# A change to a kernel

A Trainium2 kernel in raw Bass. Each change is traced through the code before it is run; then its result is given, and at the end why.

## The inputs

From the reference program:

~~~python
kernel_name = 'mk_decoder_postln_d1_seqx_r8_5469e0'
~~~

The reference program's inputs, by name, type and shape:

~~~text
x: float32 [16, 64, 512]
ctx_4096: float32 [16, 64, 512]
L0_attn_Wq: float32 [512, 512]
L0_attn_Wk: float32 [512, 128]
L0_attn_Wv: float32 [512, 128]
L0_attn_Wo: float32 [512, 512]
L0_xattn_Wq: float32 [512, 64]
L0_xattn_Wkv: float32 [1024, 64]
L0_xattn_Wout: float32 [64, 512]
L0_xattn_b_out: float32 [64]
L0_xattn_g: float32 [1, 64, 1]
L0_ffn_gate_w: float32 [16, 512]
L0_ffn_bias: float32 [16]
L0_ffn_Wg: float32 [16, 256, 512]
L0_ffn_Wu: float32 [16, 256, 512]
L0_ffn_Wd: float32 [16, 512, 256]
L0_ffn_Sg: float32 [256, 512]
L0_ffn_Su: float32 [256, 512]
L0_ffn_Sd: float32 [512, 256]
~~~

## The kernel

This version passes the check below. Parts that the changes do not touch are left out, as marked.

~~~python
from contextlib import ExitStack
import concourse.bass as bass
import concourse.mybir as mybir
import numpy as np
F32, F16, BF16, U32 = mybir.dt.float32, mybir.dt.float16, mybir.dt.bfloat16, mybir.dt.uint32
ALU = mybir.AluOpType
ACT = mybir.ActivationFunctionType
AX = mybir.AxisListType
B, S, H = 16, 64, 512
PAIRS = B // 2
HC = H // 128
NHQ, NHKV, D = 32, 8, 16
REP = NHQ // NHKV
NKV = NHKV * D
XH, XD = 8, 64
E, TOPK, I = 16, 4, 256
EPS = 1e-5
WS = 64.0
NEG = -1e30
LANES, SUBS = 96, 2
# ... lines 21 to 28 left out
def due(count):
    return not isinstance(count, int) or count > 0
def decoder_layer(nc, d):
    ctx = ExitStack()
    with ctx:
        def sb(name, shape, dt=F32):
            return ctx.enter_context(nc.sbuf_tensor(name, shape, dt))
        pairs_stack = ExitStack()
        def sb_pairs(name, shape, dt=F32):
            return pairs_stack.enter_context(nc.sbuf_tensor(name, shape, dt))
        def sem(name):
            return ctx.enter_context(nc.semaphore(name))
        ident = sb("ident", [128, 128])
# ... lines 42 to 45 left out
        xf_l = sb("xf_l", [128, PAIRS, HC, 128], F16)
        score = sb("score", [128, PAIRS, E])
# ... lines 48 to 54 stand in the diff
        wqkv_h = sb_pairs("wqkv_h", [128, HC, 768], F16)
        wqkv_l = sb_pairs("wqkv_l", [128, HC, 768], F16)
        wo = sb_pairs("wo", [128, REP, H])
# ... lines 58 to 72 left out
        x_st = sb_pairs("x_st", [128, H])
# ... lines 74 to 76 left out
        qk_cos = sb_pairs("qk_cos", [128, NHQ + NHKV, 2, 8])
# ... lines 78 to 88 stand in the diff
        st1 = sb_pairs("st1", [128, 6])
# ... lines 90 to 99 left out
        k_e = sb_pairs("k_e", [128, 2, H])
# ... lines 101 to 104 left out
        qsum = sb_pairs("qsum", [128, 8, XH])
# ... lines 106 to 113 stand in the diff
        oc = sb_pairs("oc", [128, H])
# ... lines 115 to 121 left out
        x2_st = sb_pairs("x2_st", [128, H])
# ... lines 123 to 142 stand in the diff
        s_kx, s_kxs, s_m, s_krec, s_mts = (sem(n) for n in ("s_kx", "s_kxs", "s_m", "s_krec", "s_mts"))
        s_qmm, s_qmax, s_qsub, s_qexp, s_qsum, s_qrec = (sem(n) for n in ("s_qmm", "s_qmax", "s_qsub", "s_qexp", "s_qsum", "s_qrec"))
        s_qnorm, s_qtr, s_xq = (sem(n) for n in ("s_qnorm", "s_qtr", "s_xq"))
        s_fin, s_oc, s_osq, s_var, s_vln, s_rst = (sem(n) for n in ("s_fin", "s_oc", "s_osq", "s_var", "s_vln", "s_rst"))
        s_ln2, s_rs2, s_x2st, s_x2t, s_xfh, s_xfl, s_gate, s_score = (
            sem(n) for n in ("s_ln2", "s_rs2", "s_x2st", "s_x2t", "s_xfh", "s_xfl", "s_gate", "s_score"))
        s_y2 = sem("s_y2")
        s_zero, s_ldsh, s_x2w = sem("s_zero"), sem("s_ldsh"), sem("s_x2w")
        s_out = [sem(f"s_out{i}") for i in range(4)]
# ... lines 152 to 158 stand in the diff
            iteration(1, True, True, True)
# ... lines 160 to 166 left out
        def q_runs(j, u, lag, keys, prev):
            return keys if u - 2 - lag >= 0 else prev
        def k_tile(j, u):
            return (j, u - 1) if u >= 1 else (j - 1, 7)
# ... lines 171 to 177 stand in the diff
            @block.sync
            def _(sp):
# ... lines 180 to 183 left out
                def load_x(j):
                    if due(4 * j - 3):
                        sp.wait_ge(s_ln1, 4 * j - 3)
                    sp.dma_start(x_st[:], d["x"][bass.ds(j, 1)].rearrange("o p h -> (o p) h")).then_inc(s_ld_x, 16)
# ... lines 188 to 232 left out
            def _(pe):
                def qkv(j):
                    pe.wait_ge(s_xh, j + 1)
                    pe.wait_ge(s_xl, j + 1)
                    if due(j):
                        pe.wait_ge(s_ot, j)
                    if due(4 * j - 3):
                        pe.wait_ge(s_ln1, 4 * j - 3)
                    parts = [(xt_h, wqkv_h), (xt_h, wqkv_l), (xt_l, wqkv_h)]
                    for lo, n in ((0, 512), (512, 256)):
                        for i, (x, w) in enumerate(parts):
                            for c in range(HC):
                                mm = pe.matmul(pa[:, lo:lo + n], x[:, c, :], w[:, c, lo:lo + n],
                                               start=(i == 0 and c == 0), stop=(i == 2 and c == HC - 1))
                    mm.then_inc(s_qkv, 1)
# ... lines 248 to 298 stand in the diff
                    pe.wait_ge(s_wraw, 16 * len(RAW))
                    for h in range(XH):
                        for b in range(2):
                            mm = pe.matmul(pf[64 * b:64 * b + 64, 64 * h:64 * h + 64], wv_in[:, h, :], wout_in[:, h, :],
                                           start=True, stop=True)
                    mm.then_inc(s_setp, 1)
                def attention(j):
                    pe.wait_ge(s_wl, 2)
                    qkv(j)
                    setup()
# ... lines 309 to 318 stand in the diff
                    pe.wait_ge(s_seta, SETA)
                def k_product(j, u):
# ... lines 321 to 324 left out
                        pe.wait_ge(s_kexp, 8 * j + u)
# ... lines 326 to 337 stand in the diff
                    pe.wait_ge(s_ld_ct, 16 * (j + 1))
# ... lines 339 to 352 left out
                def q_product(j, u):
# ... lines 354 to 357 left out
                        pe.wait_ge(s_qsub, 8 * j + u)
# ... lines 359 to 370 stand in the diff
                    pe.wait_ge(s_xq, 8 * j + 8)
                    for t in range(4):
                        for b in range(2):
                            mm = pe.matmul(pf[64 * b:64 * b + 64, :], m_t[:, t, b, :], x_q[:, b, t, :],
                                           start=(t == 0), stop=(t == 3))
                    mm.then_inc(s_fin, 1)
                def variance(j):
                    pe.wait_ge(s_osq, j + 1)
                    pe.matmul(pf[:], onesbd[:], osq[:], start=True, stop=True).then_inc(s_var, 1)
# ... lines 380 to 394 left out
                def iteration(j, attend, keys, prev):
                    for u in range(8):
# ... lines 397 to 409 stand in the diff
                            if u == 0:
# ... lines 411 to 434 stand in the diff
                                turn_x2(j - 1)
                            if u == 7:
                                gate(j - 1)
                        if attend and u == 7:
# ... lines 439 to 441 left out
            def _(act):
                def split_x(j):
# ... lines 444 to 446 left out
                    act.activation(xt_h[:], xt_st[:], ACT.Copy).then_inc(s_xh, 1)
                def values(j):
                    act.wait_ge(s_rope, 4 * j + 3)
                    if due(j):
                        act.wait_ge(s_pv, j)
                    for b in range(2):
                        for g in range(2):
                            act.activation(vbd[64 * g:64 * g + 64, b, :, g, :],
                                           pa[64 * b:64 * b + 64, 640:768].rearrange("p (a g d) -> p a g d", a=4, g=2)[:, :, g, :],
# ... lines 456 to 483 stand in the diff
                    act.wait_ge(s_rs1, 2 * j + 1)
                    act.activation(rstd1[:], ln1[:], ACT.Exp, scale=-0.5).then_inc(s_rs1, 1)
                def split_c(j, b):
# ... lines 487 to 489 left out
                    act.activation(cs[64 * b:64 * b + 64, b, :], ctx_st[64 * b:64 * b + 64, :], ACT.Copy).then_inc(s_ch, 1)
                def split_x1(j, b):
                    act.wait_ge(s_ln1, 4 * j + 4)
# ... lines 493 to 507 left out
                def k_out(j, u):
                    b, dt = u // 4, u % 4
                    act.wait_ge(s_ktr, 8 * j + u + 1)
                    if u == 0:
# ... lines 512 to 518 stand in the diff
                        act.wait_ge(s_m, j)
                    act.activation(kx[:], pf[:], ACT.Copy).then_inc(s_kxs, 1)
                def q_exp(j, u):
                    act.wait_ge(s_qsub, 8 * j + u + 1)
                    act.activation(q_e[:, u % 2, :], q_e[:, u % 2, :], ACT.Exp, scale=1 / WS).then_inc(s_qexp, 1)
                def q_tout(j, u):
                    b, nt = u // 4, u % 4
                    act.wait_ge(s_qtr, 8 * j + u + 1)
                    if u == 0:
# ... lines 528 to 534 stand in the diff
                        act.wait_ge(s_ln2, 4 * j - 3)
                    act.activation(oc[:], pf[:], ACT.Identity, bias=bc[:]).then_inc(s_oc, 1)
                    act.wait_ge(s_oc, j + 1)
                    act.activation(osq[:], oc[:], ACT.Square).then_inc(s_osq, 1)
                def root_o(j):
                    act.wait_ge(s_var, j + 1)
                    act.activation(ort[:], pf[:], ACT.Ln, bias=eps[:]).then_inc(s_vln, 1)
                    act.wait_ge(s_vln, j + 1)
                    act.activation(ort[:], ort[:], ACT.Exp, scale=-0.5).then_inc(s_rst, 1)
                def root2(j):
                    act.wait_ge(s_ln2, 4 * j + 3)
                    act.activation(ln2[:], mv2[:, 1:2], ACT.Ln, bias=eps[:]).then_inc(s_rs2, 1)
# ... lines 547 to 551 left out
                def score_out(j):
                    act.wait_ge(s_gate, j + 1)
                    act.activation(score[:, bass.ds(j, 1), :].rearrange("p o e -> p (o e)"), pf[:, 0:E], ACT.Copy,
                                   scale=-1 / WS).then_inc(s_score, 1)
                def setup():
                    act.wait_ge(s_wraw, 16 * len(RAW))
                    act.activation(xwq_h[:], xw_in[:, 0, :], ACT.Copy, scale=WS).then_inc(s_seta, 1)
                    act.activation(xwk_h[:], xw_in[:, 1, :], ACT.Copy, scale=-1.0).then_inc(s_seta, 1)
                    act.activation(gw_h[:], gw_in[:], ACT.Copy, scale=WS).then_inc(s_seta, 1)
                def attention(j):
                    split_x(j)
                    setup()
# ... lines 564 to 574 stand in the diff
                    split_x1(j, 0)
                    split_x1(j, 1)
                    act.wait_ge(s_setv, SETV)
                def iteration(j, attend, keys, prev):
                    for u in range(8):
                        qj, qu = q_tile(j, u, 0)
# ... lines 581 to 588 stand in the diff
                            k_out(*k_tile(j, u))
                        if prev:
# ... lines 591 to 613 left out
                        if attend:
                            if u == 1:
# ... lines 616 to 630 stand in the diff
                    act.activation(wqkv_h[:, c:c + 2, :], w_in[:, c:c + 2, :], ACT.Copy, scale=WS).then_inc(s_wh, 1)
                walk(act, attention, iteration)
            @block.vector
            def _(dve):
                def rotate(j):
                    dve.wait_ge(s_qkv, j + 1)
                    if due(j):
                        dve.wait_ge(s_qkt, j)
                    qk = pa[:, 0:H + NKV].rearrange("p (a b c) -> p a b c", b=2, c=8)
                    n = NHQ + NHKV
                    dve.tensor_tensor(qk_cos[:].rearrange("p a b c -> p a (b c)"), qk.rearrange("p a b c -> p a (b c)"),
                                      rope[:, 0, :].unsqueeze(1).to_broadcast([128, n, 16]), ALU.mult).then_inc(s_rope, 1)
                    for half in range(2):
                        dve.tensor_tensor(qk_sin[:, :, half, :], qk[:, :, 1 - half, :],
                                          rope[:, 1, 8 * half:8 * half + 8].unsqueeze(1).to_broadcast([128, n, 8]),
                                          ALU.mult).then_inc(s_rope, 1)
                    dve.wait_ge(s_rope, 4 * j + 3)
# ... lines 648 to 678 stand in the diff
                    dve.memset(pause[:], 0.0)
                    dve.bn_aggr(mv1[:], st1[:]).then_inc(s_ln1, 1)
                def norm1(j):
                    dve.wait_ge(s_rs1, 2 * j + 2)
                    dve.tensor_scalar(xres[:, bass.ds(j, 1), :].rearrange("p o h -> p (o h)"), y1[:], mv1[:, 0:1], rstd1[:],
                                      ALU.subtract, ALU.mult).then_inc(s_ln1, 1)
                def k_max(j, u):
# ... lines 686 to 688 left out
                    dve.tensor_reduce(kmx[:, u:u + 1], pk[:, 0:512], AX.X, ALU.min).then_inc(s_kmax, 1)
# ... lines 690 to 740 left out
                def setup():
                    dve.wait_ge(s_const, 16 * len(CONSTS))
                    dve.tensor_copy(mask_q[:], mask_q_in).then_inc(s_setv, 1)
                    dve.tensor_copy(mask_k[:], mask_k_in).then_inc(s_setv, 1)
                    dve.wait_ge(s_wraw, 16 * len(RAW))
                    dve.tensor_reduce(bmean[:], xvec[:, 2:2 + XD], AX.X, ALU.add).then_inc(s_setv, 1)
                    dve.wait_ge(s_seta, SETA)
                    for raw, hi, lo in ((xw_in[:, 0, :], xwq_h[:], xwq_l[:]), (gw_in[:], gw_h[:], gw_l[:])):
                        dve.scalar_tensor_tensor(lo, raw, WS, hi, ALU.mult, ALU.subtract).then_inc(s_setv, 1)
                    dve.scalar_tensor_tensor(xwk_l[:], xw_in[:, 1, :], -1.0, xwk_h[:], ALU.mult, ALU.subtract).then_inc(s_setv, 1)
                def setup_values():
# ... lines 752 to 760 stand in the diff
                                          pmean[rows, :].unsqueeze(2).to_broadcast([64, XH, XD]), ALU.subtract).then_inc(s_setv, 1)
                def attention(j):
                    setup()
                    rotate(j)
# ... lines 765 to 774 stand in the diff
                    for u in range(8):
                        qj, qu = q_tile(j, u, 0)
                        tj, tu = q_tile(j, u, 1)
                        if u == 0 and prev:
# ... lines 779 to 796 left out
                        if attend:
                            if u == 1:
                                rotate(j + 1)
# ... lines 800 to 817 stand in the diff
                                             ALU.mult, ALU.subtract).then_inc(s_wl, 1)
# ... lines 819 to 828 stand in the diff
                    pool.tensor_tensor(q, q, qrec[:, u, :].unsqueeze(2).to_broadcast([128, XH, XD]),
                                       ALU.mult).then_inc(s_qnorm, 1)
# ... lines 831 to 840 left out
                def split_c(j, b):
# ... lines 842 to 844 left out
                    pool.tensor_tensor(cs[64 - 64 * b:128 - 64 * b, b, :], ctx_st[64 * b:64 * b + 64, :],
                                       cs[64 * b:64 * b + 64, b, :], ALU.subtract).then_inc(s_cl, 1)
                def split_x1(j, b):
# ... lines 848 to 850 left out
                    pool.tensor_tensor(xs[64 - 64 * b:128 - 64 * b, b, :],
                                       xres[64 * b:64 * b + 64, bass.ds(j, 1), :].rearrange("p o h -> p (o h)"),
# ... lines 853 to 861 stand in the diff
                    pool.wait_ge(s_cl, 2 * j + 2)
# ... lines 863 to 866 left out
                def iteration(j, attend, keys, prev):
                    for u in range(8):
                        tj, tu = q_tile(j, u, 1)
# ... lines 870 to 881 left out
                        if keys and prev:
# ... lines 883 to 886 left out
                                split_c(j, 1)
# ... lines 888 to 895 stand in the diff
                                split_c(j + 1, 0)
                        if prev and u == 7:
# ... lines 898 to 903 stand in the diff
        z = sb("z", [128, 2, I])
# ... lines 905 to 921 left out
        ones = sb("ones", [128, 128], F16)
        sel = sb("sel", [128, PAIRS, E], F16)
        mask = sb("mask", [128, PAIRS, TOPK, E])
        top = sb("top", [128, PAIRS, 8])
# ... lines 926 to 945 left out
        earlier = sb("earlier", [128, E, E])
# ... lines 947 to 974 left out
        PIECES = [(0, GUC // 2), (GUC // 2, GUC)]
# ... lines 976 to 982 left out
        with nc.Block() as block:
# ... lines 984 to 1034 left out
            def _(pe):
                def shared(tiles):
                    first, behind = tiles[0], tiles[-1] + 1
# ... lines 1038 to 1146 left out
            def _(act):
# ... lines 1148 to 1152 left out
                def shared(tiles):
                    first, behind = tiles[0], tiles[-1] + 1
# ... lines 1155 to 1170 left out
                def split_gu(s, piece):
                    lo, hi = PIECES[piece]
# ... lines 1173 to 1252 left out
            def _(dve):
# ... lines 1254 to 1358 left out
                def split_gu(s, piece):
                    lo, hi = PIECES[piece]
                    dve.scalar_tensor_tensor(w_l[:, s, lo:hi], gu_raw[:, s, lo:hi], WS, w_h[:, s, lo:hi],
                                             ALU.mult, ALU.subtract).then_inc(s_gul, 1)
                def split_x(h, sub):
                    hi = xg_h[:, h, :, LANES * sub:LANES * sub + LANES]
# ... lines 1365 to 1457 left out
def layouts(i):
# ... lines 1459 to 1462 left out
    wo = i["L0_attn_Wo"].reshape(NHKV, REP, D, H).transpose(1, 0, 2, 3).reshape(REP, 128, H)
# ... lines 1464 to 1468 left out
    ang = (np.arange(S, dtype=np.float32)[:, None] * inv[None, :]).astype(np.float32)
    cos, sin = np.cos(ang) / np.float32(WS), np.sin(ang) / np.float32(WS)
    rope = np.stack([np.concatenate([cos, cos], 1), np.concatenate([-sin, sin], 1)], 1)
    q = np.arange(S)
# ... lines 1473 to 1478 stand in the diff
    gu, down = gu.reshape(E + 1, 128, -1), down.reshape(E + 1, 128, -1)
    return {
        "wgu": c(gu[1:].reshape(E * 128, -1)), "wdn": c(down[1:].reshape(E * 128, -1)), "wsh": c(np.concatenate([gu[0], down[0]], 1)),
        "tri": np.triu(np.ones((128, 128), np.float16), 1),
# ... lines 1483 to 1488 left out
        "xw": c(np.stack([dup(i["L0_xattn_Wq"].T), dup(xwkv[:H].T)], 1)),
        "wv": c(xwkv[H:].reshape(XH, XD, XD).transpose(1, 0, 2)),
        "wout": c(i["L0_xattn_Wout"].T.reshape(XH, XD, XD).transpose(1, 0, 2)),
        "xvec": c(np.concatenate([dup(b[:, None]), dup(g[:, None]), np.broadcast_to(b, (128, XD))], 1)),
# ... lines 1493 to 1499 stand in the diff
def kernel(**inputs):
    import concourse.bacc as bacc
    from concourse.bass_utils import run_bass_kernel_spmd
    arrays = {f"{n}_dram": a for n, a in layouts({n: np.asarray(a) for n, a in inputs.items()}).items()}
# ... lines 1504 to 1509 left out
~~~

## The check

Each version is built for the chip and then run in the instruction-level simulator with its race detector on. The run must end, and the outputs must be finite and agree with the reference within bounds. A version can fail by a data race, a semaphore race, a deadlock, NaN or inf, wrong values, a read of memory that it has not written, or a refusal by the build. The simulator fills memory that was never written with NaN and refuses most reads of bytes that still belong to an earlier tile.

## Change 1, to the kernel above

~~~diff
--- before.py
+++ after.py
@@ -48,7 +48,11 @@
         sh_raw_t = sb("sh_raw", [128, WEXP])
         before = sb("before", [128, E, E])
         rope = sb_pairs("rope", [128, 2, 16])
-        kmask = sb_pairs("kmask", [128, NHKV])
+        kmask = sb_pairs("kmask", [128, 2])
+        ones_gd = sb_pairs("ones_gd", [128, 2 * D])
+        identb = sb_pairs("identb", [128, 128], BF16)
+        pick_g = sb_pairs("pick_g", [128, 4, 128], BF16)
+        bias_t = sb_pairs("bias_t", [128, 512], BF16)
         mask_q = sb_pairs("mask_q", [128, 128], BF16)
         mask_k = sb_pairs("mask_k", [128, NHKV, S], BF16)
         onesbd = sb_pairs("onesbd", [128, 128])
@@ -78,11 +82,10 @@
         qk_sin = sb_pairs("qk_sin", [128, NHQ + NHKV, 2, 8])
         vbd = sb_pairs("vbd", [128, 2, 4, 2, D])
         q_t = sb_pairs("q_t", [128, 2, REP, S])
-        kbd = sb_pairs("kbd", [128, 2, NHKV, S])
-        prob = sb_pairs("prob", [128, 2, 16, S])
-        amax = sb_pairs("amax", [128, 2, 16])
-        asum = sb_pairs("asum", [128, 2, 16])
-        arec = sb_pairs("arec", [128, 2, 16])
+        kbd = sb_pairs("kbd", [128, 2, 2, S])
+        amax = sb_pairs("amax", [128, 2, 4, 4])
+        shift = sb_pairs("shift", [128, 2, 128, 2], BF16)
+        arec = sb_pairs("arec", [128, 512])
         prob_t = sb_pairs("prob_t", [128, 2, 4, 256])
         o_t = sb_pairs("o_t", [128, REP, 2, S])
         y1 = sb_pairs("y1", [128, H])
@@ -106,8 +109,9 @@
         qrec = sb_pairs("qrec", [128, 8, XH])
         q_e = sb_pairs("q_e", [128, 2, H])
         x_q = sb_pairs("x_q", [128, 2, 4, H])
-        mask_q_in = prob[:].rearrange("p b g m -> p (b g m)")[:, 0:128]
-        mask_k_in = prob[:, 1, 0:NHKV, :]
+        staged = prob_t[:].rearrange("p b g c -> p (b g c)")
+        mask_q_in, mask_k_in = staged[:, 0:128], staged[:, 128:640].rearrange("p (g m) -> p g m", m=S)
+        pick_in, bias_in = staged[:, 640:1152].rearrange("p (g m) -> p g m", m=128), staged[:, 1152:1664]
         zero = sb_pairs("zero", [128, H])
         w_in = k_t[:].rearrange("p b t c -> p (b t c)")[:, 0:HC * 768].rearrange("p (c n) -> p c n", c=HC)
         xw_in = x_q[:].rearrange("p b t c -> p (b t c)")[:, 0:2 * H].rearrange("p (c n) -> p c n", c=2)
@@ -123,20 +127,18 @@
         sh_raw = sh_raw_t[:]
         x2_rows = nc.dram_tensor("x2_rows", (B * S, H), F32, kind="Internal").ap()
         y_rows = nc.dram_tensor("y_rows", (TILES * LANES, H), F32, kind="Internal").ap()
-        pa = ctx.enter_context(nc.psum_tensor("pa", [128, 1536], F32))
-        pf = ctx.enter_context(nc.psum_tensor("pf", [128, 512], F32))
-        pk = ctx.enter_context(nc.psum_tensor("pk", [128, 1024], F32))
-        px = ctx.enter_context(nc.psum_tensor("px", [128, 1024], F32))
-        pgu = pk[:].rearrange("p (i c) -> p i c", i=2)
-        py = px[:].rearrange("p (i c) -> p i c", i=2)
-        pzt = pf[:, 0:256]
+        pa = pairs_stack.enter_context(nc.psum_tensor("pa", [128, 2048], F32))
+        pf = pairs_stack.enter_context(nc.psum_tensor("pf", [128, 512], F32))
+        pk = pairs_stack.enter_context(nc.psum_tensor("pk", [128, 512], F32))
+        px = pairs_stack.enter_context(nc.psum_tensor("px", [128, 512], F32))
+        pt = pairs_stack.enter_context(nc.psum_tensor("pt", [128, 512], F32))
         s_const, s_wraw, s_wqkv, s_wh, s_wl = (sem(n) for n in ("s_const", "s_wraw", "s_wqkv", "s_wh", "s_wl"))
-        s_setv, s_setp, s_seta = sem("s_setv"), sem("s_setp"), sem("s_seta")
+        s_setv, s_setp, s_seta, s_setg = sem("s_setv"), sem("s_setp"), sem("s_seta"), sem("s_setg")
         s_ld_xt, s_ld_x, s_ld_c, s_ld_ct = (sem(n) for n in ("s_ld_xt", "s_ld_x", "s_ld_c", "s_ld_ct"))
         s_xh, s_xl, s_qkv, s_rope, s_vbd = (sem(n) for n in ("s_xh", "s_xl", "s_qkv", "s_rope", "s_vbd"))
         s_qkt, s_qts, s_kbd, s_sc = (sem(n) for n in ("s_qkt", "s_qts", "s_kbd", "s_sc"))
-        s_amax, s_asub, s_aexp, s_asum, s_arec = (sem(n) for n in ("s_amax", "s_asub", "s_aexp", "s_asum", "s_arec"))
-        s_anorm, s_pt, s_pts, s_pv, s_ot, s_wo = (sem(n) for n in ("s_anorm", "s_pt", "s_pts", "s_pv", "s_ot", "s_wo"))
+        s_amax, s_shift, s_sht, s_bias, s_sct, s_aexp = (sem(n) for n in ("s_amax", "s_shift", "s_sht", "s_bias", "s_sct", "s_aexp"))
+        s_pv, s_aln, s_arec, s_ot, s_wo = (sem(n) for n in ("s_pv", "s_aln", "s_arec", "s_ot", "s_wo"))
         s_ln1, s_rs1 = sem("s_ln1"), sem("s_rs1")
         s_ch, s_cl, s_x1h, s_x1l = (sem(n) for n in ("s_ch", "s_cl", "s_x1h", "s_x1l"))
         s_kmm, s_kmax, s_kexp, s_ktr, s_kts = (sem(n) for n in ("s_kmm", "s_kmax", "s_kexp", "s_ktr", "s_kts"))
@@ -152,7 +154,7 @@
         s_route, s_gu, s_sg, s_z, s_zh, s_zl, s_y, s_acc = (
             sem(n) for n in ("s_route", "s_gu", "s_sg", "s_z", "s_zh", "s_zl", "s_y", "s_acc"))
         s_stat3, s_rs3, s_norm3 = sem("s_stat3"), sem("s_rs3"), sem("s_norm3")
-        SETA, SETV, SETM = 3, 15, 10
+        SETA, SETV, SETM, SETG = 3, 16, 11, 3
         def walk(eng, attention, iteration):
             attention(0)
             iteration(0, True, True, False)
@@ -171,7 +173,7 @@
         def k_runs(u, keys, prev):
             return keys if u >= 1 else prev
         CONSTS = [("ident", ident), ("rope", rope), ("kmask", kmask), ("mask_q", mask_q_in), ("mask_k", mask_k_in),
-                  ("onesbd", onesbd)]
+                  ("onesbd", onesbd), ("ones_gd", ones_gd), ("pick_g", pick_in), ("bias_t", bias_in)]
         RAW = [("wo", wo), ("xw", xw_in), ("wv", wv_in), ("wout", wout_in), ("xvec", xvec),
                ("gw", gw_in), ("gbias", gbias), ("before", before)]
         with nc.Block() as block:
@@ -248,51 +250,57 @@
                 def turn_qk(j):
                     pe.wait_ge(s_rope, 4 * j + 4)
                     for r in range(REP):
-                        pe.transpose(pa[:, 1024 + 128 * r:1152 + 128 * r],
+                        pe.transpose(pa[:, 1536 + 128 * r:1664 + 128 * r],
                                      qk_cos[:, :, :, :].rearrange("p a b c -> p (a b c)")[:, 128 * r:128 * r + 128], ident[:])
+                    pe.transpose(pa[:, 1024:1152],
+                                 qk_cos[:, :, :, :].rearrange("p a b c -> p (a b c)")[:, H:H + NKV], ident[:]).then_inc(s_qkt, 1)
+                def scores(j):
+                    pe.wait_ge(s_qts, j + 1)
+                    pe.wait_ge(s_kbd, j + 1)
                     pe.wait_ge(s_vbd, 4 * j + 4)
-                    pe.transpose(pa[:, 768:896],
-                                 qk_cos[:, :, :, :].rearrange("p a b c -> p (a b c)")[:, H:H + NKV], ident[:]).then_inc(s_qkt, 1)
-                def scores(j, b):
-                    if b == 0:
-                        pe.wait_ge(s_qts, j + 1)
-                        pe.wait_ge(s_kbd, j + 1)
-                    else:
-                        pe.wait_ge(s_asub, 2 * j + 1)
-                    for rp in range(2):
-                        out = pa[:, 512 * rp:512 * rp + 512]
-                        pe.matmul(out, mask_q[:], mask_k[:].rearrange("p g m -> p (g m)"), start=True, stop=False)
-                        mm = pe.matmul(out, q_t[:, b, 2 * rp:2 * rp + 2, :].rearrange("p r q -> p (r q)"),
-                                       kbd[:, b].rearrange("p g m -> p (g m)"), start=False, stop=True)
+                    for g in range(4):
+                        pe.matmul(pa[:, 512 * g:512 * g + 512], mask_q[:], mask_k[:].rearrange("p g m -> p (g m)"),
+                                  start=True, stop=False)
+                    for b in range(2):
+                        for rp in range(2):
+                            for g in range(4):
+                                lo, rows = 512 * g + 256 * b, slice(32 * g, 32 * g + 32)
+                                out = pa[:, lo:lo + 256].rearrange("p (i r m) -> p r i m", i=2, r=2)[:, rp]
+                                mm = pe.matmul(out, q_t[rows, b, 2 * rp:2 * rp + 2, :].rearrange("p r q -> p (r q)"),
+                                               kbd[rows, b].rearrange("p i m -> p (i m)"), start=False, stop=(b == 1 and rp == 1))
                     mm.then_inc(s_sc, 1)
-                PT_BANK = [1024, 0, 512, 1024]
-                def turn_prob(j, t):
-                    b, half = t // 2, t % 2
-                    pe.wait_ge(s_anorm, 2 * j + b + 1)
-                    if t == 1:
-                        pe.wait_ge(s_asub, 2 * j + 2)
-                    if t == 3:
-                        pe.wait_ge(s_pts, 4 * j + 1)
-                    for g in range(2):
-                        gp = 2 * half + g
+                def turn_shift(j):
+                    pe.wait_ge(s_shift, 2 * j + 2)
+                    for b in range(2):
                         for rp in range(2):
-                            lo = PT_BANK[t] + 256 * g + 128 * rp
-                            mm = pe.transpose(pa[:, lo:lo + 128],
-                                              prob[:, b, 8 * rp + 2 * gp:8 * rp + 2 * gp + 2, :].rearrange("p g m -> p (g m)"),
-                                              ident[:])
-                    mm.then_inc(s_pt, 1)
+                            lo = 256 * b + 128 * rp
+                            mm = pe.matmul(pa[:, lo:lo + 128], shift[:, b, :, rp], identb[:], start=True, stop=True)
+                    mm.then_inc(s_sht, 1)
+                def scores_t(j):
+                    pe.wait_ge(s_bias, j + 1)
+                    for g in range(4):
+                        pe.matmul(pa[:, 512 * g:512 * g + 512], pick_g[:, g, :], bias_t[:], start=True, stop=False)
+                    for b in range(2):
+                        for g in range(4):
+                            lo, rows = 512 * g + 256 * b, slice(32 * g, 32 * g + 32)
+                            mm = pe.matmul(pa[:, lo:lo + 256], kbd[rows, b].rearrange("p i m -> p (i m)"),
+                                           q_t[rows, b].rearrange("p r q -> p (r q)"), start=False, stop=(b == 1))
+                    mm.then_inc(s_sct, 1)
                 def weigh_values(j):
+                    pe.wait_ge(s_aexp, 2 * j + 2)
                     for b in range(2):
-                        pe.wait_ge(s_pts, 4 * j + 2 * b + 2)
                         for gp in range(4):
-                            mm = pe.matmul(pa[32 * gp:32 * gp + 32, 256 * b:256 * b + 256],
-                                           vbd[:, b, gp].rearrange("p g d -> p (g d)"), prob_t[:, b, gp, :],
+                            pe.matmul(pa[32 * gp:32 * gp + 32, 256 * b:256 * b + 256],
+                                      vbd[:, b, gp].rearrange("p g d -> p (g d)"), prob_t[:, b, gp, :], start=True, stop=True)
+                    for b in range(2):
+                        for gp in range(4):
+                            mm = pe.matmul(pa[32 * gp:32 * gp + 32, 512 + 256 * b:768 + 256 * b], ones_gd[:], prob_t[:, b, gp, :],
                                            start=True, stop=True)
                     mm.then_inc(s_pv, 1)
                 def out_proj(j):
                     pe.wait_ge(s_ot, j + 1)
                     for r in range(REP):
-                        mm = pe.matmul(pa[:, 512:1024], o_t[:, r].rearrange("p b q -> p (b q)"), wo[:, r, :],
+                        mm = pe.matmul(pa[:, 1024:1536], o_t[:, r].rearrange("p b q -> p (b q)"), wo[:, r, :],
                                        start=(r == 0), stop=(r == REP - 1))
                     mm.then_inc(s_wo, 1)
                 def setup():
@@ -309,10 +317,10 @@
                     pe.wait_ge(s_const, 16 * len(CONSTS))
                     turn_qk(j)
                     pe.wait_ge(s_setv, SETM)
-                    scores(j, 0)
-                    scores(j, 1)
-                    for t in range(4):
-                        turn_prob(j, t)
+                    scores(j)
+                    pe.wait_ge(s_setg, SETG)
+                    turn_shift(j)
+                    scores_t(j)
                     weigh_values(j)
                     out_proj(j)
                     pe.wait_ge(s_setv, SETV)
@@ -326,12 +334,12 @@
                     pe.matmul(pk[:, 0:512], xwk_h[:, 128 * dt:128 * dt + 128], cs[:, b, :], start=True, stop=False)
                     pe.matmul(pk[:, 0:512], xwk_l[:, 128 * dt:128 * dt + 128], cs[:, b, :], start=False,
                               stop=True).then_inc(s_kmm, 1)
-                def k_turn(j, u):
+                def k_turn(j, u, behind):
                     pe.wait_ge(s_kexp, 8 * j + u + 1)
-                    if due(8 * j + u):
-                        pe.wait_ge(s_kts, 8 * j + u)
+                    if due(behind):
+                        pe.wait_ge(s_xq, behind)
                     for t in range(4):
-                        mm = pe.transpose(pk[:, 512 + 128 * t:640 + 128 * t], k_e[:, u % 2, 128 * t:128 * t + 128], ident[:])
+                        mm = pe.transpose(pt[:, 128 * t:128 * t + 128], k_e[:, u % 2, 128 * t:128 * t + 128], ident[:])
                     mm.then_inc(s_ktr, 1)
                 def k_contract(j):
                     pe.wait_ge(s_kts, 8 * j + 8)
@@ -359,12 +367,12 @@
                     pe.matmul(px[:, 0:512], xs[:, b, 128 * nt:128 * nt + 128], xwq_h[:], start=True, stop=False)
                     pe.matmul(px[:, 0:512], xs[:, b, 128 * nt:128 * nt + 128], xwq_l[:], start=False,
                               stop=True).then_inc(s_qmm, 1)
-                def q_turn(j, u):
+                def q_turn(j, u, behind):
                     pe.wait_ge(s_qnorm, 8 * j + u + 1)
-                    if due(8 * j + u):
-                        pe.wait_ge(s_xq, 8 * j + u)
+                    if due(behind):
+                        pe.wait_ge(s_kts, behind)
                     for t in range(4):
-                        mm = pe.transpose(px[:, 512 + 128 * t:640 + 128 * t], q_e[:, u % 2, 128 * t:128 * t + 128], ident[:])
+                        mm = pe.transpose(pt[:, 128 * t:128 * t + 128], q_e[:, u % 2, 128 * t:128 * t + 128], ident[:])
                     mm.then_inc(s_qtr, 1)
                 def final(j):
                     pe.wait_ge(s_mts, j + 1)
@@ -397,13 +405,17 @@
                         qj, qu = q_tile(j, u, 0)
                         tj, tu = q_tile(j, u, 2)
                         if q_runs(j, u, 2, keys, prev):
-                            q_turn(tj, tu)
+                            q_turn(tj, tu, 8 * j + u - 1 if keys else 8 * PAIRS - (u == 0))
                         if keys:
                             k_product(j, u)
-                        if k_runs(u, keys, prev):
-                            k_turn(*k_tile(j, u))
+                        if attend and u == 5:
+                            scores_t(j + 1)
                         if q_runs(j, u, 0, keys, prev):
                             q_product(qj, qu)
+                        if prev and u == 4:
+                            final(j - 1)
+                        if k_runs(u, keys, prev):
+                            k_turn(*k_tile(j, u), 8 * j + u - 3)
                         if prev and u == 5:
                             variance(j - 1)
                         if prev:
@@ -411,24 +423,16 @@
                                 k_contract(j - 1)
                             if u == 2:
                                 k_matrix(j - 1)
-                            if u == 4:
-                                final(j - 1)
                         if attend:
                             if u == 1:
                                 qkv(j + 1)
                             if u == 2:
                                 turn_qk(j + 1)
                             if u == 3:
-                                scores(j + 1, 0)
+                                scores(j + 1)
                             if u == 4:
-                                scores(j + 1, 1)
-                            if u == 5:
-                                turn_prob(j + 1, 0)
-                                turn_prob(j + 1, 1)
+                                turn_shift(j + 1)
                             if u == 6:
-                                turn_prob(j + 1, 2)
-                                turn_prob(j + 1, 3)
-                            if u == 7:
                                 weigh_values(j + 1)
                         if prev:
                             if u == 6:
@@ -456,28 +460,26 @@
                                            ACT.Copy, scale=1 / WS).then_inc(s_vbd, 1)
                 def q_out(j):
                     act.wait_ge(s_qkt, j + 1)
-                    if due(2 * j):
-                        act.wait_ge(s_sc, 2 * j)
+                    if due(j):
+                        act.wait_ge(s_sct, j)
                     act.activation(q_t[:].rearrange("p b r q -> p r b q"),
-                                   pa[:, 1024:1536].rearrange("p (r b q) -> p r b q", r=REP, b=2), ACT.Copy).then_inc(s_qts, 1)
+                                   pa[:, 1536:2048].rearrange("p (r b q) -> p r b q", r=REP, b=2), ACT.Copy).then_inc(s_qts, 1)
+                def shift_out(j):
+                    act.wait_ge(s_sht, j + 1)
+                    act.activation(bias_t[64:128, :], pa[64:128, 0:512], ACT.Copy).then_inc(s_bias, 1)
                 def a_exp(j, b):
-                    act.wait_ge(s_asub, 2 * j + b + 1)
-                    act.activation(prob[:, b], prob[:, b], ACT.Exp, scale=D ** -0.5).then_inc(s_aexp, 1)
-                PT_BANK = [1024, 0, 512, 1024]
-                def prob_out(j, t):
-                    b, half = t // 2, t % 2
-                    act.wait_ge(s_pt, 4 * j + t + 1)
-                    if t == 0:
-                        if due(j):
-                            act.wait_ge(s_pv, j)
-                    act.activation(prob_t[:, b, 2 * half:2 * half + 2, :].rearrange("p g c -> p (g c)"),
-                                   pa[:, PT_BANK[t]:PT_BANK[t] + 512], ACT.Copy).then_inc(s_pts, 1)
-                def o_out(j):
+                    act.wait_ge(s_sct, j + 1)
+                    if due(j):
+                        act.wait_ge(s_pv, j)
+                    act.activation(prob_t[:, b], pa[:].rearrange("p (g b c) -> p g b c", g=4, b=2)[:, :, b, :],
+                                   ACT.Exp, scale=D ** -0.5).then_inc(s_aexp, 1)
+                def a_total(j):
                     act.wait_ge(s_pv, j + 1)
                     if due(j):
-                        act.wait_ge(s_wo, j)
-                    act.activation(o_t[:].rearrange("p r b q -> p b r q"),
-                                   pa[:, 0:512].rearrange("p (b r q) -> p b r q", r=REP, b=2), ACT.Copy).then_inc(s_ot, 1)
+                        act.wait_ge(s_ot, j)
+                    act.activation(arec[:], pa[:, 512:1024], ACT.Ln).then_inc(s_aln, 1)
+                    act.wait_ge(s_aln, j + 1)
+                    act.activation(arec[:], arec[:], ACT.Exp, scale=-1.0).then_inc(s_arec, 1)
                 def root1(j):
                     act.wait_ge(s_ln1, 4 * j + 3)
                     act.activation(ln1[:], mv1[:, 1:2], ACT.Ln, bias=eps[:]).then_inc(s_rs1, 1)
@@ -512,7 +514,7 @@
                         if due(j):
                             act.wait_ge(s_kx, j)
                     act.activation(k_t[:, b, :, 128 * dt:128 * dt + 128],
-                                   pk[:, 512:1024].rearrange("p (t c) -> p t c", t=4), ACT.Copy).then_inc(s_kts, 1)
+                                   pt[:].rearrange("p (t c) -> p t c", t=4), ACT.Copy).then_inc(s_kts, 1)
                 def kx_out(j):
                     act.wait_ge(s_kx, j + 1)
                     if due(j):
@@ -528,7 +530,7 @@
                         if due(j):
                             act.wait_ge(s_fin, j)
                     act.activation(x_q[:, b, :, 128 * nt:128 * nt + 128],
-                                   px[:, 512:1024].rearrange("p (t c) -> p t c", t=4), ACT.Copy).then_inc(s_xq, 1)
+                                   pt[:].rearrange("p (t c) -> p t c", t=4), ACT.Copy).then_inc(s_xq, 1)
                 def centre(j):
                     act.wait_ge(s_fin, j + 1)
                     if due(4 * j - 3):
@@ -564,11 +566,11 @@
                     act.wait_ge(s_setv, SETM)
                     values(j)
                     q_out(j)
+                    shift_out(j)
+                    act.wait_ge(s_setg, SETG)
                     a_exp(j, 0)
                     a_exp(j, 1)
-                    for t in range(4):
-                        prob_out(j, t)
-                    o_out(j)
+                    a_total(j)
                     split_c(j, 0)
                     split_c(j, 1)
                     root1(j)
@@ -581,8 +583,8 @@
                         tj, tu = q_tile(j, u, 2)
                         if attend and u == 0:
                             split_x(j + 1)
-                        if attend and u == 7:
-                            o_out(j + 1)
+                        if attend and u == 5:
+                            shift_out(j + 1)
                         if q_runs(j, u, 2, keys, prev):
                             q_tout(tj, tu)
                         if k_runs(u, keys, prev):
@@ -616,15 +618,12 @@
                                 values(j + 1)
                             if u == 2:
                                 q_out(j + 1)
-                            if u in (3, 4):
-                                a_exp(j + 1, u - 3)
                             if u == 5:
-                                prob_out(j + 1, 0)
-                                prob_out(j + 1, 1)
+                                a_exp(j + 1, 0)
+                                a_exp(j + 1, 1)
                             if u == 6:
                                 split_c(j + 1, 0)
-                                prob_out(j + 1, 2)
-                                prob_out(j + 1, 3)
+                                a_total(j + 1)
                 act.preload_act_table_set("natural_log_exp_and_others")
                 act.wait_ge(s_wqkv, 16)
                 for c in range(0, HC, 2):
@@ -648,31 +647,36 @@
                     dve.tensor_tensor(qk_cos[:], qk_cos[:], qk_sin[:], ALU.add).then_inc(s_rope, 1)
                 def key_blocks(j):
                     dve.wait_ge(s_qkt, j + 1)
-                    if due(2 * j):
-                        dve.wait_ge(s_sc, 2 * j)
+                    if due(j):
+                        dve.wait_ge(s_sct, j)
                     dve.tensor_tensor(kbd[:],
-                                      pa[:, 768:896].rearrange("p (b m) -> p b m", b=2).unsqueeze(2).to_broadcast([128, 2, NHKV, S]),
-                                      kmask[:].unsqueeze(1).unsqueeze(3).to_broadcast([128, 2, NHKV, S]), ALU.mult).then_inc(s_kbd, 1)
-                def a_softmax(j, b):
-                    sc = pa[:, 0:1024].rearrange("p (g m) -> p g m", m=S)
-                    dve.wait_ge(s_sc, 2 * j + b + 1)
-                    dve.tensor_reduce(amax[:, b, :], sc, AX.X, ALU.max).then_inc(s_amax, 1)
-                    dve.wait_ge(s_amax, 2 * j + b + 1)
-                    if due(4 * j - 2 + 2 * b):
-                        dve.wait_ge(s_pt, 4 * j - 2 + 2 * b)
-                    dve.tensor_tensor(prob[:, b], sc, amax[:, b, :].unsqueeze(2).to_broadcast([128, 16, S]),
-                                      ALU.subtract).then_inc(s_asub, 1)
-                def a_total(j, b):
-                    dve.wait_ge(s_aexp, 2 * j + b + 1)
-                    dve.tensor_reduce(asum[:, b, :], prob[:, b], AX.X, ALU.add).then_inc(s_asum, 1)
-                    dve.wait_ge(s_asum, 2 * j + b + 1)
-                    if due(2 * j - 1 + b):
-                        dve.wait_ge(s_anorm, 2 * j - 1 + b)
-                    dve.reciprocal(arec[:, b, :], asum[:, b, :]).then_inc(s_arec, 1)
+                                      pa[:, 1024:1152].rearrange("p (b m) -> p b m", b=2).unsqueeze(2).to_broadcast([128, 2, 2, S]),
+                                      kmask[:].unsqueeze(1).unsqueeze(3).to_broadcast([128, 2, 2, S]), ALU.mult).then_inc(s_kbd, 1)
+                def a_max(j):
+                    sc = pa[:].rearrange("p (g b x m) -> p g b x m", g=4, b=2, m=S)
+                    dve.wait_ge(s_sc, j + 1)
+                    if due(j):
+                        dve.wait_ge(s_sht, j)
+                    for b in range(2):
+                        dve.tensor_reduce(amax[:, b], sc[:, :, b], AX.X, ALU.max).then_inc(s_amax, 1)
+                    top = amax[:].rearrange("p b g x -> p b (g x)")
+                    hi = shift[:, :, 64:72, :].rearrange("p b c r -> p b (c r)")
+                    lo = shift[:, :, 96:104, :].rearrange("p b c r -> p b (c r)")
+                    dve.wait_ge(s_amax, 2 * j + 2)
+                    dve.tensor_scalar(hi, top, -1.0, None, ALU.mult).then_inc(s_shift, 1)
+                    dve.wait_ge(s_shift, 2 * j + 1)
+                    dve.scalar_tensor_tensor(lo, top, -1.0, hi, ALU.mult, ALU.subtract).then_inc(s_shift, 1)
+                def o_norm(j):
+                    dve.wait_ge(s_arec, j + 1)
+                    if due(j):
+                        dve.wait_ge(s_wo, j)
+                    dve.tensor_tensor(o_t[:].rearrange("p r b q -> p b r q"),
+                                      pa[:, 0:512].rearrange("p (b r q) -> p b r q", r=REP, b=2),
+                                      arec[:].rearrange("p (b r q) -> p b r q", r=REP, b=2), ALU.mult).then_inc(s_ot, 1)
                 def norm1_stats(j):
                     dve.wait_ge(s_wo, j + 1)
                     dve.wait_ge(s_ld_x, 16 * (j + 1))
-                    dve.tensor_tensor(y1[:], pa[:, 512:1024], x_st[:], ALU.add).then_inc(s_ln1, 1)
+                    dve.tensor_tensor(y1[:], pa[:, 1024:1536], x_st[:], ALU.add).then_inc(s_ln1, 1)
                     dve.wait_ge(s_ln1, 4 * j + 1)
                     dve.bn_stats(st1[:], y1[:]).then_inc(s_ln1, 1)
                     dve.wait_ge(s_ln1, 4 * j + 2)
@@ -752,9 +756,9 @@
                     dve.wait_ge(s_setp, 1)
                     dve.tensor_reduce(pmean[:], pf[:].rearrange("p (h o) -> p h o", o=XD), AX.X, ALU.add).then_inc(s_setv, 1)
                     dve.scalar_tensor_tensor(bc[:], bmean[:], -1 / XD, xvec[:, 0:1], ALU.mult, ALU.add).then_inc(s_setv, 1)
-                    dve.wait_ge(s_setv, 11)
+                    dve.wait_ge(s_setv, 12)
                     dve.tensor_scalar(pmean[:], pmean[:], 1 / XD, None, ALU.mult).then_inc(s_setv, 1)
-                    dve.wait_ge(s_setv, 13)
+                    dve.wait_ge(s_setv, 14)
                     for b in range(2):
                         rows = slice(64 * b, 64 * b + 64)
                         dve.tensor_tensor(pbd[rows, :, b, :], pf[rows, :].rearrange("p (h o) -> p h o", o=XD),
@@ -765,10 +769,8 @@
                     key_blocks(j)
                     setup_values()
                     dve.wait_ge(s_setv, SETM)
-                    for b in range(2):
-                        a_softmax(j, b)
-                    for b in range(2):
-                        a_total(j, b)
+                    a_max(j)
+                    o_norm(j)
                     norm1_stats(j)
                     norm1(j)
                 def iteration(j, attend, keys, prev):
@@ -800,18 +802,16 @@
                             if u == 2:
                                 key_blocks(j + 1)
                             if u == 3:
-                                a_softmax(j + 1, 0)
-                            if u == 4:
-                                a_total(j + 1, 0)
-                                a_softmax(j + 1, 1)
-                            if u == 5:
-                                a_total(j + 1, 1)
+                                a_max(j + 1)
+                            if u == 7:
+                                o_norm(j + 1)
                         if prev and u == 5:
                             norm2_stats(j - 1)
                 dve.memset(vbd[:], 0.0).then_inc(s_setv, 1)
                 dve.memset(zero[:], 0.0).then_inc(s_setv, 1)
                 dve.memset(pbd[:], 0.0).then_inc(s_setv, 1)
                 dve.memset(eps[:], EPS).then_inc(s_setv, 1)
+                dve.memset(shift[:], 0.0).then_inc(s_setv, 1)
                 for c in range(0, HC, 2):
                     dve.wait_ge(s_wh, c // 2 + 1)
                     dve.scalar_tensor_tensor(wqkv_l[:, c:c + 2, :], w_in[:, c:c + 2, :], WS, wqkv_h[:, c:c + 2, :],
@@ -819,10 +819,11 @@
                 walk(dve, attention, iteration)
             @block.gpsimd
             def _(pool):
-                def a_norm(j, b):
-                    pool.wait_ge(s_arec, 2 * j + b + 1)
-                    pool.tensor_tensor(prob[:, b], prob[:, b], arec[:, b, :].unsqueeze(2).to_broadcast([128, 16, S]),
-                                       ALU.mult).then_inc(s_anorm, 1)
+                def setup():
+                    pool.wait_ge(s_const, 16 * len(CONSTS))
+                    pool.tensor_copy(identb[:], ident[:]).then_inc(s_setg, 1)
+                    pool.tensor_copy(pick_g[:], pick_in).then_inc(s_setg, 1)
+                    pool.tensor_copy(bias_t[0:64, :], bias_in[0:64, :]).then_inc(s_setg, 1)
                 def q_norm(j, u):
                     pool.wait_ge(s_qrec, 8 * j + u + 1)
                     q = q_e[:, u % 2, :].rearrange("p (h d) -> p h d", d=XD)
@@ -853,9 +854,7 @@
                                        xs[64 * b:64 * b + 64, b, :], ALU.subtract).then_inc(s_x1l, 1)
                 def attention(j):
                     split_x(j)
-                    a_norm(j, 0)
-                    a_norm(j, 1)
-                    pool.wait_ge(s_anorm, 2 * j + 2)
+                    setup()
                     split_c(j, 0)
                     pool.wait_ge(s_cl, 2 * j + 1)
                     split_c(j, 1)
@@ -888,8 +887,6 @@
                             if u in (1, 2):
                                 split_x1(j, u - 1)
                         if attend:
-                            if u in (4, 5):
-                                a_norm(j + 1, u - 4)
                             if u == 6:
                                 if due(8 * j + u - 2):
                                     pool.wait_ge(s_qnorm, 8 * j + u - 2)
@@ -898,6 +895,13 @@
                             keep_x2(j - 1)
                 walk(pool, attention, iteration)
         pairs_stack.close()
+        pa = ctx.enter_context(nc.psum_tensor("pa_r", [128, 1536], F32))
+        pf = ctx.enter_context(nc.psum_tensor("pf_r", [128, 512], F32))
+        pk = ctx.enter_context(nc.psum_tensor("pk_r", [128, 1024], F32))
+        px = ctx.enter_context(nc.psum_tensor("px_r", [128, 1024], F32))
+        pgu = pk[:].rearrange("p (i c) -> p i c", i=2)
+        py = px[:].rearrange("p (i c) -> p i c", i=2)
+        pzt = pf[:, 0:256]
         w_h = sb("w_h", [128, 2, WEXP], F16)
         w_l = sb("w_l", [128, 2, WEXP], F16)
         sg = sb("sg", [128, 2, I])
@@ -1473,6 +1477,14 @@
     mask_k = np.where(q[None, :] > q[:, None], np.float32(NEG), np.float32(0))[:, None, :].repeat(NHKV, 1)
     mask_q = np.tile(np.eye(S, dtype=np.float32), (1, 2))
     mask_q, mask_k = (np.concatenate([m, np.zeros_like(m)], 0) for m in (mask_q, mask_k))
+    pick_g = np.zeros((128, 4, 2, S), np.float32)
+    for gp in range(4):
+        for half in range(2):
+            pick_g[0:S, gp, half] = np.eye(S)
+            pick_g[[64 + 2 * gp + half, 96 + 2 * gp + half], gp, half] = 1
+    pick_g = pick_g.reshape(128, 4, 128)
+    bias_t = np.where(q[:, None] > q[None, :], np.float32(NEG), np.float32(0))[:, None, :].repeat(2 * REP, 1).reshape(S, 512)
+    bias_t = np.concatenate([bias_t, np.zeros_like(bias_t)], 0)
     wg, wu, wd = (np.concatenate([i["L0_ffn_S" + n][None], i["L0_ffn_W" + n]], 0) for n in "gud")
     gu = np.stack([wg, wu], 1).transpose(0, 3, 1, 2).reshape(E + 1, HC, 128, 2 * I).transpose(0, 2, 1, 3)
     down = wd.transpose(0, 2, 1).reshape(E + 1, I // 128, 128, H).transpose(0, 2, 1, 3)
@@ -1493,7 +1505,9 @@
         "gw": c(i["L0_ffn_gate_w"].T.reshape(HC, 128, E).transpose(1, 0, 2)),
         "gbias": c(np.broadcast_to(i["L0_ffn_bias"], (128, E))),
         "ident": np.eye(128, dtype=np.float32), "rope": c(dup(rope)),
-        "kmask": c(np.repeat(np.eye(NHKV, dtype=np.float32), D, 0)),
+        "kmask": c(np.tile(np.repeat(np.eye(2, dtype=np.float32), D, 0), (4, 1))),
+        "ones_gd": c(np.kron(np.eye(2, dtype=np.float32), np.ones((S, D), np.float32))),
+        "pick_g": c(pick_g), "bias_t": c(bias_t),
         "mask_q": c(mask_q), "mask_k": c(mask_k),
         "onesbd": c(np.kron(np.eye(2, dtype=np.float32), np.full((S, S), 1 / S, np.float32))),
     }
~~~

### Trace

1. Hunks in order.
 - SBUF: `kmask` becomes [128,2]. `ones_gd`, `identb`, `pick_g`, `bias_t` and `shift` are new. `kbd` shrinks, `prob` and `asum` go, and `arec` becomes [128,512].
 - Staging: constants move from `prob` to `prob_t` (`staged`, columns 0:1664).
 - PSUM: `pa` has 4 banks; `pf`, `pk`, `px` and the new `pt` have 1 each. All close with `pairs_stack`, and all but `pt` are re-made afterwards.
 - Semaphores: `s_shift, s_sht, s_bias, s_sct, s_aln, s_setg` are new; SETV=16, SETM=11, SETG=3.
 - PE: `turn_qk`, `scores`, `turn_shift`, `scores_t`, `weigh_values` and `out_proj` are rewritten. `k_turn` and `q_turn` both write `pt` and take `behind`.
 - ACT: `shift_out`, `a_exp`, `a_total`; `k_out` and `q_tout` read `pt`.
 - DVE: `key_blocks`, `a_max`, `o_norm`, and one more memset. Pool: `setup` replaces `a_norm`.
 - Host: `pick_g`, `bias_t`, `ones_gd`, `kmask`.

2. Space. PSUM is 4+1+1+1+1 = 8 banks, then 3+1+2+2 = 8 after the close. SBUF per partition: removed are 8192 (`prob`), 3072 (`kbd`) and 256 (`asum`, old `arec`). Added are 2048+1024+128+256+1024+1024. The total shrinks.

3. Setup counts. DVE increments `s_setv` with 5 memsets, 2 masks, `bmean`, and 3 low halves, giving 11 = SETM. `pmean` is 12, `bc` 13, the scaled `pmean` 14, and the two `pbd` writes 15 and 16 = SETV. The literals 12 and 14 match. Pool makes three `s_setg` increments, which is SETG.

4. Staged bytes. Does `a_exp(0)` overwrite constants in `prob_t` before they are copied? ACT waits SETM (masks copied) and `act.wait_ge(s_setg, SETG)` before `a_exp`, so the constants in view are safe. `wv_in`, `wout_in` and `gw_in` are defined in left-out lines and cannot be checked.

5. Score algebra. `q_t` partition is 16·head + d. Rows 32g:32g+32 hold heads 2g and 2g+1, and the new `kmask` selects (p//16)%2. Output column is 512g+256b+128i+64rp+m, which `a_max` reads as (g b x m) with x=(i,r). `hi` lands in shift columns 64+2g+i and `lo` in 96+2g+i. `turn_shift` places them on those partitions, with column 256b+64r+q. `pick_g` adds rows m, 64+2g+half and 96+2g+half. `bias_t` masks m>q. The values agree.

6. Row tiles and flags. Could two row tiles hit one bank, which the Trainium skill's PSUM page calls an error? Row group g writes only bank g in `scores` and `scores_t`. Each bank has one `start=True` over 512 columns, and later parts accumulate. Row starts 0/32/64/96 are legal. `weigh_values` uses column tiles, each writing its own quadrant.

7. `pa` lifetimes, j to j+1.
 - `scores` waits `s_qts`, `s_kbd` and `s_vbd`, so the readers of banks 3, 2 and 1 are done; `rotate` finished earlier.
 - `turn_shift` waits `s_shift` 2j+2, after both reductions.
 - `scores_t` waits `s_bias`; `weigh_values` waits `s_aexp` 2j+2; `out_proj` waits `s_ot`.
 - The next `qkv` waits `s_ot` and `s_ln1`, so banks 0 to 2 are free.
 - `shift` is guarded by `s_sht`, `arec` by `s_ot`, `o_t` by `s_wo`, and `kbd`/`q_t` by `s_sct`.
 - `bias_t` rewrites follow `s_sht`, which PE raises after the earlier `scores_t`; the skill says matmuls complete in program order.

8. Operands. `o_norm` has one PSUM input. `a_total` takes Ln of sums near or above 1. Pool touches only SBUF. No illegal operand appears.

9. `pt`, middle trip. `q_runs` tests `u - 2 - lag`, so the q tile at lag 2 is 8j+u-4; the `q_tile` body is left out, but these counts fit only that. At (j,u), `q_turn` writes tile 8j+u-4 after `pe.wait_ge(s_kts, behind)` with 8j+u-1, which covers the k tile 8j+u-2 turned just before. `k_turn` then writes tile 8j+u-1 after `s_xq` ≥ 8j+u-3, which covers that q tile. While q and k alternate, every reader of `pt` is waited for.

10. `pt`, first trips: j=0, u=1,2,3. No `q_turn` runs because `prev` is False. `behind` is -2, -1, 0, so `k_turn` has no `pt` wait, and k follows k. Is `k_out` of tile 0 finished before tile 1 is turned at u=2? `k_turn` waits `s_kexp` ≥ 2. On ACT, `k_out` of tile 0 heads iteration u=1, and the exponent of tile 1 appears to come later in that iteration (its call is left out). ACT is strict FIFO by the skill, so the later increment plausibly covers the reader. This closes only through ACT order.

11. `pt`, last trips: j=8 with `keys` False and `prev` True (the `else 8 * PAIRS - (u == 0)` arm exists for this).
 - u=0: `q_turn` tile 60 waits `s_kts` 63; `k_turn` tile 63 waits `s_xq` 61.
 - u=1: `q_turn` tile 61 waits `s_kts` 64. `k_runs(1, False, True)` is False, so no `k_turn` follows.
 - u=2: `q_turn` tile 62 waits `s_qnorm` ≥ 63 and `s_kts` ≥ 64, the latter already met. It overwrites `pt`, which ACT's `q_tout` of tile 61 reads.
 
 The removed line `pe.wait_ge(s_xq, 8 * j + u)` demanded 62 here. Nothing printed in the new version does.

12. Does some chain still order `q_tout`(61) before `q_turn`(62)? `s_qnorm` 63 comes from Pool's `q_norm`(62), which waits only `s_qrec` 63. That comes from DVE sums behind `q_exp`(62). With lag 0, ACT runs `q_exp`(62) at u=0, while `q_tout`(61) runs at u=1, later in the ACT queue. ACT FIFO therefore does not help, unlike step 10. Other PE waits between the two turns: `k_contract(7)` is at u=0, before tile 61. `q_product`(63) at u=1 depends on DVE's `s_qsub` and the x1 splits, neither needing `s_xq`. `k_matrix` at u=2 stands after `q_turn`. `final` waits `s_xq` only at u=4. The write by PE and the read by ACT are thus unordered in the same bank. At u=3, tile 63 has the same gap against `q_tout`(62) unless a left-out `k_matrix` wait happens to cover it.

13. Deadlock check. At u=5 ACT's `shift_out` needs `turn_shift` from PE u=4, and PE's `scores_t` needs that `shift_out`; both run forward. `final` at u=4 needs `s_xq` = 8j, raised by ACT at u=3. No cycle is visible.

14. Weighing. Arithmetic, banks, counts and space hold. The fault is the shared `pt` bank in the drain: consecutive `q_turn` calls wait only on `s_kts`, so PE can write the bank while ACT still reads the earlier tile. It is missing on every schedule as an ordering, and a race detector should report it. The first-trip k-after-k case is a weaker second candidate of the same kind. The forecast is a data race on `pt`.

Verdict before the run: it fails with a data race (chance of passing: 13 in 100).

### Result

The version failed with a data race.

~~~text
PsumBankConflict: PSUM bank conflict (core 0): Activation READ(pt) and the earlier PE WRITE(pt) both use PSUM bank 7, partitions 0-31, and nothing orders them: the earlier instruction is PE instruction #1783 and engine Activation is only synchronized with PE instructions through #1777.
Prior Instruction I-1439 :  PE Matmult out=[dt.float32@pt_set+384:[[512, 128], [1, 128]]] in=[dt.float32@ident_set:[[128, 128], [1, 128]], dt.float32@q_e_set+384:[[1024, 128], [1, 128]]] start_tensor_calc=True stop_tensor_calc=True is_transpose=True tile_size=(128, 128) tile_position=(0, 0)  update:S[s_qtr]++1
Current Instruction I-2105 : ACT Activation wait:S[s_qtr]>=62 out=[dt.float32@x_q_set+2176:[[4096, 128], [512, 4], [1, 128]]] in=[dt.float32@pt_set:[[512, 128], [1, 512]], 0, 1, 0] func=ActivationFunctionType.Copy  update:S[s_xq]++1
~~~

## Trying a fix

Steps 11 and 12 found it. ACT's wait `s_qtr` >= 62 and `x_q` offset 2176 mark `q_tout` of tile 61. PE #1783 writes `pt` from the even slot of `q_e`, so it is `q_turn` of tile 62; ACT is ordered only through #1777. Both turns need their own evacuation waits back beside `behind`; step 10's case likely held by ACT order.

~~~diff
--- before.py
+++ after.py
@@ -337,4 +337,6 @@
                 def k_turn(j, u, behind):
                     pe.wait_ge(s_kexp, 8 * j + u + 1)
+                    if due(8 * j + u):
+                        pe.wait_ge(s_kts, 8 * j + u)
                     if due(behind):
                         pe.wait_ge(s_xq, behind)
@@ -370,4 +372,6 @@
                 def q_turn(j, u, behind):
                     pe.wait_ge(s_qnorm, 8 * j + u + 1)
+                    if due(8 * j + u):
+                        pe.wait_ge(s_xq, 8 * j + u)
                     if due(behind):
                         pe.wait_ge(s_kts, behind)
~~~

Tile 62 now waits for `s_xq` 62 and tile 63 for 63, so each drain turn follows the previous read of `pt`. The `s_kts` waits do the same for the first k tiles. Both waits stood in the passing kernel and ask only for ACT work queued in earlier trips, so a deadlock is unlikely. No count or space total changes. What remains is a later fault hidden by this stop, or wrong values from the new softmax. Chance of passing: 82 in 100.

The patched version passed the check.

The pass confirms that the missing order in the drain was the fault, and the patch cures it; it was not run on a chip. Between alternating turns the restored waits repeat counts that PE has already waited for, so no overlap there is given up. "Both turns need their own evacuation waits" is not shown for `k_turn`: the `s_kts` hunk was not tested alone, and its case rests on ACT calls left out of view.

## Why change 1 failed

The rule is in the Trainium skill's PSUM page: two engines that access one bank and quadrant need an order between them. Before the change `pe.wait_ge(s_xq, 8 * j + u)` gave it in every trip; alternation with `k_turn` replaces it only while k tiles still come. The page says the chip does not arbitrate and colliding reads return wrong data, so an overlap on a chip would do harm (not run).

The trace in hindsight. Steps 11 and 12 decided it, and they hold; the result settles the pair of tiles 61 and 62. The doubt of step 12 about tile 63 is not settled by the message; the patched version guards it anyway with `s_xq` ≥ 63. Step 10's first-trip case is closed through ACT order and a left-out call. The patched version adds `s_kts` ≥ 8j+u there, but the failed run went through those trips without that wait and gave no report on them. Steps 4, 9, 10 and 12 rested in part on left-out lines.

To carry over. When two producers come to share one PSUM bank and each waits only for the other's reader, check the prologue and drain trips where one producer stops and the other follows itself.
